# A change to a kernel

A Trainium2 kernel in raw Bass. Each change is traced through the code before it is run; then its result is given, and at the end why.

## The inputs

From the reference program:

~~~python
kernel_name = 'mk_conv_attn_hybrid_d2_conv_nchw256_r4_57004c'
~~~

The reference program's inputs, by name, type and shape:

~~~text
x: float32 [8, 64, 56, 56]
L0_conv_weight: float32 [64, 576]
L1_attn_Wq: float32 [64, 64]
L1_attn_bq: float32 [64]
L1_attn_Wk: float32 [64, 64]
L1_attn_bk: float32 [64]
L1_attn_Wv: float32 [64, 64]
L1_attn_bv: float32 [64]
L1_ffn_gate_w: float32 [64, 16]
L1_ffn_gate_b: float32 [16]
L1_ffn_w1: float32 [16, 64, 128]
L1_ffn_w2: float32 [16, 64, 128]
L1_ffn_w3: float32 [16, 128, 64]
~~~

## The kernel

This version passes the check below. Parts that the changes do not touch are left out, as marked.

~~~python
import concourse.bass as bass
from concourse import mybir
from contextlib import ExitStack
f32 = mybir.dt.float32
f32r = mybir.dt.float32r
i32 = mybir.dt.int32
u32 = mybir.dt.uint32
ALU = mybir.AluOpType
ACT = mybir.ActivationFunctionType
AX = mybir.AxisListType
BATCHES, CHANNELS, SIDE = 8, 64, 56
TOKENS = SIDE * SIDE
ROWS = 8
CHUNK = ROWS * SIDE
CHUNKS = TOKENS // CHUNK
ALL = BATCHES * CHUNKS
TILE = 112
PER = CHUNK // TILE
# ... lines 19 to 26 left out
PAIRS = SLICE // 2
# ... lines 28 to 31 left out
def most_tiles(chunks):
    return -(-TOP * chunks * CHUNK // SLOTS) + EXPERTS - 1
class Group:
    def __init__(self, image, first, chunks, tile, size):
# ... lines 36 to 39 left out
        self.part = slice(first * PER, (first + chunks) * PER)
        self.tiles = chunks * PER
        self.routed_at, self.room = self.end, tile + 2 * self.pairs
LONE_PAIRS = 4
GROUPS = [Group(image, 0, CHUNKS, 0, PAIRS) for image in range(BATCHES - 1)]
GROUPS.append(Group(BATCHES - 1, 0, FIRST_PART, 0, LONE_PAIRS))
GROUPS.append(Group(BATCHES - 1, FIRST_PART, CHUNKS - FIRST_PART, 2 * GROUPS[-1].pairs, LONE_PAIRS))
GROUP_SLICES = [(g, k, pairs) for g, group in enumerate(GROUPS) for k, pairs in enumerate(group.slices)]
SLICES = len(GROUP_SLICES)
SLICES_BEFORE = [sum(len(group.slices) for group in GROUPS[:g]) for g in range(len(GROUPS) + 1)]
LONE, DOUBLE = SLICES_BEFORE[BATCHES - 1], SLICES_BEFORE[BATCHES - 2]
SORTED_ROOM = [max(group.tile + 2 * group.pairs for group in GROUPS if group.image % 2 == p) for p in range(2)]
assert SORTED_MOST == most_tiles(CHUNKS)
def group_of(m):
    return next(g for g, group in enumerate(GROUPS) if m < group.end)
def fx_buffer(e):
    return (e - DOUBLE) % 2 if e >= DOUBLE else 0
def fx_loads(e, part):
    return sum(1 for k in range(e + 1) if fx_buffer(k) == fx_buffer(e) and GROUP_SLICES[k][2] > FX_PARTS[part][0])
OCOLS = CHANNELS + 1
XN2S = CHUNKS + 1
GN_EPS, LN_EPS = 1e-5, 1e-5
ROWS_MOVED = 16 * TOP * PER
assert SLICE % 2 == 0 and TOKENS % CHUNK == 0
LAG = {"pre": -CHUNKS, "post": 1, "experts": CHUNKS + 4}
SCATTERED_TO = (0, 0, 9, 19, PER * CHUNKS)
COMBINES = {4: ((1, 0),), 5: ((0, 1), (1, 2)), 6: ((0, 3), (1, 4)), 8: ((0, 5), (1, 6))}
COMBINES_LAST = {4: ((1, 0),), 5: ((0, 1), (1, 2)), 6: ((0, 3), (1, 4)), 7: ((0, 5),), 8: ((0, 6),)}
GATHERS = {4: (0, 1), 5: (2, 3), 6: (4, 5), 7: (6,)}
NORM2_AT, NORM1_AT, RSTD_AT = 6, 12, 18
MOVES_AT = {4: (13, 16, 19, 22), 8: (1, 4, 8, 12, 15, 17, 19, 21), 9: (1, 4, 8, 11, 13, 15, 17, 19, 21),
            10: (0, 2, 4, 8, 12, 14, 16, 18, 20, 22)}
MOVES_AT_STORED = (4, 8, 12, 14, 16, 18, 20, 22)
COMBINE_AT, COMBINED_AT = (4, 18, 21), (6, 21, 23)
LATE = ALL + 5
LATE_CHUNK = ALL - 2 * CHUNKS
TURN = LONE + LAG["experts"]
EXPERTS_END = SLICES + LAG["experts"]
CODES_AT = {CHUNKS * (g + 1) + 3: g for g in range(BATCHES - 1)}
CODES_AT.update({GROUPS[-2].routed_at + 1: BATCHES - 1, TURN: BATCHES})
SCATTERS_LAST = {GROUPS[-2].routed_at + 1: (0, 1), GROUPS[-2].routed_at + 2: (2, 3), ALL: (4, 5, 6)}
LAST = LATE + 2 * CHUNKS - 1
# ... lines 82 to 88 stand in the diff
PICK_STEPS_ROUTED = [(16, "picked"), (17, "compared"), (17, "gate_exp"), (18, "gates")]
EXPERT_STEPS = sorted(
    (3 + 4 * g + at, order, name, g) for g in range(PAIRS) for at, order, name in
    ((0, 1, "fx"), (1, 3, "hidden"), (2, 4, "gated"), (4, 0, "turn"), (min(6, 21 - 4 * g), 5, "down")))
QUERIES, QUERIES_LOW = 4, 3
TOKS = CHUNKS + 2
# ... lines 95 to 101 stand in the diff
KEY_TILES = -(-TOKENS // 128)
COMBINE_AT_LAST, COMBINED_AT_LAST = (KEY_TILES, KEY_TILES + 3), (KEY_TILES + 2, KEY_TILES + 5)
GIVING = TILES - KEY_TILES
OWN = PER - GIVING
GIVEN = 128 - TILE
FILLED = GIVING * TILE // GIVEN
# ... lines 108 to 113 stand in the diff
    return BOTH + CHUNKS * (n % CHUNKS % 2 == 0)
def passes_before(n):
    return sum(passes(k) for k in range(n))
def early(n):
    return (4, 1, 5, 1, 5, 1, 5)[n % CHUNKS] if 2 <= n < ALL else 0
def maximum_of(n, m):
    if n == 0:
        return divmod(m, FULL + 1)
    many = FULL * (CHUNKS - 1)
    if m < many or passes(n) == BOTH:
        return m // FULL, m % FULL
    return (m - many, FULL) if m < many + CHUNKS - 1 else (CHUNKS - 1, m - many - CHUNKS + 1)
def queries_of(n, j):
    c = n % CHUNKS
    first = c % QUERIES * CHUNK + j * WIDE + (CHUNK - FULL * WIDE) * (c % 2)
    return slice(first, first + (CHUNK - FULL * WIDE if c == CHUNKS - 1 and j == FULL else WIDE))
def wait_apart(engine, sem, value):
    if value > 0:
        engine.wait_ge(sem, value)
        engine.nop(nofuse=True)
def wait_past(engine, sem, value):
    if value > 0:
        engine.wait_ge(sem, value)
# ... lines 137 to 140 left out
        self.engine, self.sem, self.start, self.count = engine, sem, start, 0
    def __call__(self, instruction, apart=False):
# ... lines 143 to 145 left out
class At:
    def __init__(self, u, c):
        self.u, self.c, self.static = u, c, isinstance(c, int)
        self.n = CHUNKS * u + c
        self.attends = 0 <= u < BATCHES
        self.beside = self.n < ALL
        self.ahead = self.attends and not (u == BATCHES - 1 and self.static and c == CHUNKS - 1)
        self.asks = self.attends and self.n + 2 < ALL
        self.routes = next((g for g, group in enumerate(GROUPS) if group.routed_at == self.n), None)
# ... lines 155 to 160 left out
    def active(self, stage):
        if stage == "stats":
            return 0 <= self.u + 2 < BATCHES
        return 0 <= self.n - LAG[stage] < (SLICES if stage == "experts" else ALL)
    def scatters(self):
        if self.n in SCATTERS_LAST:
            first = CHUNKS * (BATCHES - 1)
            return [(first + c, j) for c in SCATTERS_LAST[self.n] for j in range(PER)]
        if not 0 <= self.u - 1 < BATCHES - 1 or self.c + 1 >= len(SCATTERED_TO):
# ... lines 170 to 172 left out
    def gathers(self):
        if self.n >= ALL:
            return [k for _, k in At(*divmod(self.n + 1, CHUNKS)).combines()]
        return [CHUNKS * image + c for image, place in ((self.u - 3, self.c + CHUNKS), (self.u - 2, self.c))
                if 0 <= image < BATCHES - 2 for c in GATHERS.get(place, ())]
    def combines(self):
        if self.n >= LATE:
            return [(2, ALL - 2 * CHUNKS + self.n - LATE)] if self.n <= LAST else []
        for image, place in ((self.u - 3, self.c + CHUNKS), (self.u - 2, self.c)):
            table = COMBINES_LAST if image == BATCHES - 3 else COMBINES
            if place in table and 0 <= image < BATCHES - 2:
# ... lines 184 to 208 left out
    def combined_before(self):
        return sum(len(At(*divmod(n, CHUNKS)).combines()) for n in range(self.n))
    def batch(self, stage):
        return GROUPS[self.group()].image if stage == "experts" else (self.n - LAG[stage]) // CHUNKS
    def group(self):
        return GROUP_SLICES[self.index("experts")][0]
    def slice_tile(self):
        return GROUPS[self.group()].tile + GROUP_SLICES[self.index("experts")][1] * 2 * GROUPS[self.group()].size
    def pair_count(self):
        return GROUP_SLICES[self.index("experts")][2]
    def pairs_before(self):
        return sum(pairs for _, _, pairs in GROUP_SLICES[:self.index("experts")])
# ... lines 221 to 224 left out
def steps_of(at):
    return STEPS + (KEY_STEPS_SOON if at.c == CHUNKS - 1 or at.routes is not None else KEY_STEPS)
def pick_steps(at):
    before = At(*divmod(at.n - 1, CHUNKS))
    out = [(step, name, before) for step, name in PICK_STEPS if before.active("post") and before.routes is None]
    return out + [(step, name, at) for step, name in PICK_STEPS_ROUTED if at.active("post") and at.routes is not None]
# ... lines 231 to 255 left out
def build(nc, x, conv_w, wq, bq, wk, bk, wv, bv, gate_w, gate_b, w1, w2, w3, out):
# ... lines 257 to 264 left out
    with ctx:
# ... lines 266 to 270 left out
        pair_mean = sb("pair_mean", [128, 128])
        before = sb("before", [TILE, TILE])
# ... lines 273 to 278 left out
        not_first = {n: sb(f"not_first{n}", [TILE, EXPERTS * n]) for n in sorted({group.tiles for group in GROUPS})}
# ... lines 280 to 292 left out
        x_st = sb("x_st", [128, CHUNK // 2])
        gn_stats = sb("gn_stats", [128, CHUNKS, 6])
        gn_mv = sb("gn_mv", [128, 2])
        gn_mean, gn_d, gn_q, gn_e, gn_var, gn_rstd, gn_bias = [
            sb(f"gn_{n}", [128, 1]) for n in ("mean", "d", "q", "e", "var", "rstd", "bias")]
        xh = sb("xh", [128, 2, ROWS + 1, SIDE])
        x_now = sb("x_now", [128, 2, CHUNK // 2])
        xg = sb("xg", [128, ROWS + 1, PAD])
        x_conv = sb("x_conv", [128, CHUNK // 2])
# ... lines 302 to 311 left out
        q_a = sb("q_a", [128, QUERIES, CHUNK], f32r)
        q_b = sb("q_b", [128, QUERIES_LOW, CHUNK], f32r)
        prob = [sb(f"prob{i}", [128, CHUNK]) for i in range(PROBS)]
        max_part = [sb(f"max_part{p}", [WIDE, FULL + 1, CHUNKS]) for p in range(2)]
        max_neg = sb("max_neg", [WIDE, 2 * FULL + 1])
        z_s = sb("z_s", [128, CHUNK])
# ... lines 318 to 320 left out
        xn2T = sb("xn2T", [128, CHUNK])
# ... lines 322 to 354 left out
        first_image = [spare[c // 4][:, c % 4 * (CHUNK // 2):(c % 4 + 1) * (CHUNK // 2)] for c in range(CHUNKS)]
# ... lines 356 to 358 left out
        out_s = sb("out_s", [CHANNELS, CHUNK])
# ... lines 360 to 363 left out
        ps_y = pb("ps_y", [128, 512])
        ps_z = pb("ps_z", [128, 512])
        names = """weights_in conv_w_in w12_in w_twice wt_done wt_ready aug_link aug_ready qk_prod_done qk_hi_ready qk_ready consts pool_chain
            w12_link w12_ready image_in0 image_in1 image_in2 image_in3 image_in4 image_in5 image_in6 w3_in x_st_in stats_done gn_link gn_mean_ready gn_mean_done gn_dev_ready gn_var_done
            gn_var_ready gn_rstd_ready gn_scale_ready xh_in0 xh_in1 xg_ready border_ready
# ... lines 369 to 373 left out
            gate_ready picks_ready total_done total_ready rank_done rank_ready rt_link slots_ready experts_ready
# ... lines 375 to 379 left out
        def cols(c):
            return bass.ds(c * CHUNK, CHUNK)
        def tiles(c):
            return bass.ds(c * PER, PER)
        def tokens_of(n):
            return slice(n % TOKS * PER, (n % TOKS + 1) * PER)
        def key_tiles(p):
            return k_a[p][:].rearrange("p (t k) -> p t k", k=128)
        def keys_of(p, c):
            k = key_tiles(p)
            if c < CHUNKS - 1:
                return [(0, CHUNK, k[:, c * PER:(c + 1) * PER, 0:TILE])]
            own = OWN * TILE
            return [(0, own, k[:, KEY_TILES - OWN:KEY_TILES, 0:TILE]), (own, CHUNK, k[:, 0:FILLED, TILE:128])]
        def wide(ap, shape):
            return ap.to_broadcast(shape)
        def half_of(c, half):
            return bass.ds(c * CHUNK + half * (CHUNK // 2), CHUNK // 2)
        def halo(at, half):
            return slice(1 if at.c == 0 and half == 0 else 0, ROWS if at.c == CHUNKS - 1 and half == 1 else ROWS + 1)
# ... lines 400 to 402 left out
        def _(sp):
# ... lines 404 to 417 left out
            def load_slice(at, part):
# ... lines 419 to 426 left out
                if part == 0:
                    for parity in range(2):
                        wait_apart(sp, s[f"scattered{parity}"], moved(GROUPS[nxt.group()].end, parity))
                if e > DOUBLE:
                    wait_apart(sp, s["s_done"], (BATCHES - 1) * CHUNKS * KEY_TILES)
# ... lines 432 to 469 left out
            def body(at, following=None):
                if at.active("stats"):
# ... lines 472 to 479 left out
                if at.active("post"):
                    r = at.index("post")
# ... lines 482 to 524 left out
            for n in range(LAST + 1):
                at, nxt = [At(*divmod(m, CHUNKS)) for m in (n, n + 2)]
                body(at, (nxt.u + 1, nxt.c) if nxt.u + 1 < BATCHES else None)
            sp.wait_ge(s["stored"], 16 * ALL)
        @block.gpsimd
        def _(pool):
# ... lines 531 to 535 left out
            chain(g.memset(pair_mean[:], 0.25))
            pm = pair_mean[:].rearrange("p (j k) -> p j k", k=2)
# ... lines 538 to 541 left out
            for half in range(2):
                mine, other = slice(64 * half, 64 * half + 64), slice(64 - 64 * half, 128 - 64 * half)
                chain(g.tensor_copy(pair_mean[mine, other], pair_mean[mine, mine]))
# ... lines 545 to 601 left out
            def gather(k, j):
# ... lines 603 to 606 left out
                for m in range(TOP):
                    g.indirect_dma_start(
                        out=got[k % 2][m][:, j, :], out_offset=None, in_=sorted_y[b % 2][0:GROUPS[group_of(k)].room * SLOTS],
# ... lines 610 to 619 left out
            def norm2(at):
                wait_apart(pool, s["ln2_link"], (at.index("post") + 1) * 3)
                g.tensor_tensor(ln2_s[:, 1, :], ln2_s[:, 0, :], minus_half[0:TILE, :], ALU.pow).then_inc(s["r_rstd"], 1)
            def group_rstd(b):
                wait_apart(pool, s["gn_var_ready"], b + 1)
                g.tensor_tensor(gn_rstd[:], gn_var[:], minus_half[:, 0:1], ALU.pow).then_inc(s["gn_rstd_ready"], 1)
            def body(at):
# ... lines 627 to 629 left out
                if at.active("post"):
# ... lines 631 to 633 left out
                if at.active("stats") and at.c == CHUNKS - 1:
# ... lines 635 to 666 left out
        def _(act):
            a = nc.scalar
            def normed(at):
# ... lines 670 to 673 left out
                parts = [(slice(64 * half, 64 * half + 64), halo(at, half)) for half in range(2)] \
                    if at.c in (0, CHUNKS - 1) else [(slice(0, 128), slice(0, ROWS + 1))]
# ... lines 676 to 679 left out
            def tokens(at):
# ... lines 681 to 684 left out
                a.activation(tok[:, tokens_of(n), :].rearrange("p (h j) c -> p h j c", h=2),
                             ps_y[0:TILE, 0:PER * CHANNELS].rearrange("p (j h c) -> p h j c", j=2, h=2), ACT.Copy)\
                    .then_inc(s["tok_ready"], 1)
            def turned(at):
                n = at.index("pre")
                act.wait_ge(s["xt_done"], n + 1)
                for first, last, to in keys_of(at.batch("pre") % 2, at.c):
                    done = a.activation(to, ps_y[:, first:last].rearrange("p (t k) -> p t k", k=to.shape[2]), ACT.Copy)
                done.then_inc(s["k_ready"], 1)
            def turned2(at):
                r = at.index("post")
                act.wait_ge(s["r_t_done"], r + 1)
                wait_past(act, s["logit_done"], r)
                a.activation(xn2T[:], ps_y[:, 0:CHUNK], ACT.Copy).then_inc(s["r_t_ready"], 1)
            def gate_exp(at):
                r = at.index("post")
# ... lines 701 to 703 left out
            def combined(k):
                act.wait_ge(s["c_t_done"], k + 1)
                wait_past(act, s["stored"], k * 16)
                a.activation(out_s[:], ps_y[0:CHANNELS, 0:CHUNK], ACT.Copy).then_inc(s["out_ready"], 1)
# ... lines 708 to 737 left out
            events = {"normed": normed, "tokens": tokens, "turned": turned, "turned2": turned2}
            def next_queries(n):
                act.wait_ge(s["q_done"], n + 1)
                a.activation(q_a[:, n % CHUNKS % QUERIES, :], ps_y[:, 0:CHUNK], ACT.Copy)\
                    .then_inc(s["qa_ready"], 1)
            def next_shift(n):
                wait_apart(act, s["shiftT_done"], n + 1)
                a.activation(q_a[0:1, n % CHUNKS % QUERIES, :], ps_y[0:1, 0:CHUNK], ACT.Copy)\
                    .then_inc(s["shift_ready"], 1)
            def body(at):
                experts = expert_steps(at)
                for i in range(at.steps()):
                    if at.attends:
                        act.wait_ge(s["s_done"], at.n * KEY_TILES + (i + 1))
                        a.activation(prob[(at.n * KEY_TILES + i) % PROBS][:], ps_s[(at.n * KEY_TILES + i) % 2][:, 0:CHUNK], ACT.Exp).then_inc(s["p_ready"], 1)
                    if i == Z_AFTER and at.active("post"):
                        act.wait_ge(s["pv_done"], (at.index("post") + 1) * KEY_TILES)
                        wait_past(act, s["outp_done"], at.index("post"))
                        a.activation(z_s[:], ps_o[:, 0:CHUNK], ACT.Copy).then_inc(s["z_ready"], 1)
# ... lines 757 to 798 left out
        def _(dve):
# ... lines 800 to 811 left out
            def spread(link, source, which, ln_s):
                for j in range(PER):
                    last = v.bn_stats(ln_st[:, which, j, :], source[:, j, :])
                link(last)
                for j in range(PER):
                    last = v.bn_aggr(ln_mv[:, which, j, :], ln_st[:, which, j, :])
                link(last)
                v.tensor_scalar(ln_s[:, 0, :], ln_mv[:, which, :, 1], LN_EPS, None, ALU.add).then_inc(link.sem, 1)
            def normal(out, source, which, j, ln_s):
                return v.tensor_scalar(out, source, ln_mv[:, which, j, 0:1], ln_s[:, 1, j:j + 1], ALU.subtract, ALU.mult)
            def stats(at):
                n = at.n + 2 * CHUNKS
                if at.u == -2:
                    for c in range(CHUNKS):
                        dve.wait_ge(s[f"image_in{c}"], 32)
                        v.bn_stats(gn_stats[:, c, :], first_image[c]).then_inc(s["stats_done"], 1)
                else:
                    dve.wait_ge(s["x_st_in"], (n - CHUNKS + 1) * 32)
                    v.bn_stats(gn_stats[:, bass.ds(at.c, 1), :].rearrange("p a b -> p (a b)"), x_st[:]).then_inc(s["stats_done"], 1)
                if not (at.static and at.c == CHUNKS - 1):
                    return
                b = at.u + 2
                wait_apart(dve, s["stats_done"], (b + 1) * CHUNKS)
                v.bn_aggr(gn_mv[:], gn_stats[:].rearrange("p a b -> p (a b)")).then_inc(s["gn_mean_ready"], 1)
# ... lines 836 to 848 stand in the diff
                link(v.tensor_tensor(gn_q[:], gn_mean[:], gn_rstd[:], ALU.mult))
                v.tensor_scalar(gn_bias[:], gn_q[:], -1.0, None, ALU.mult).then_inc(s["gn_scale_ready"], 1)
            def border(at):
                n = at.index("pre")
                if at.c in (0, CHUNKS - 1):
                    wait_past(dve, s["conv_done"], n)
                    edge = xg[0:64, 0:1, :] if at.c == 0 else xg[64:128, ROWS:ROWS + 1, :]
                    v.memset(edge, 0.0).then_inc(s["border_ready"], 1)
            def conv(at):
                n = at.index("pre")
                dve.wait_ge(s["conv_done"], n + 1)
                wait_past(dve, s["tt_done"], n)
                v.tensor_tensor(x_conv[:], ps_z[:, 0:CHUNK // 2], x_now[:, n % 2, :], ALU.add)\
                    .then_inc(s["xconv_ready"], 1)
            def norm1(at):
                n = at.index("pre")
                dve.wait_ge(s["tok_ready"], n + 1)
                spread(Link(dve, s["ln_link"], n * 3), tok[:, tokens_of(n), :], 0, ln_s)
            def apply1(at):
                n, p = at.index("pre"), at.batch("pre") % 2
                link = Link(dve, s["xn_link"], n * 2)
                dve.wait_ge(s["ln_rstd"], n + 1)
                if at.c < CHUNKS - 1:
                    parts = [(slice(0, PER), v_s[p][0:TILE, tiles(at.c), KEYS])]
                else:
                    parts = [(slice(0, OWN), v_s[p][0:TILE, KEY_TILES - OWN:KEY_TILES, KEYS]),
                             (slice(OWN, PER), v_give[:, :, KEYS])]
# ... lines 876 to 887 left out
            def next_queries(n):
                dve.wait_ge(s["qa_ready"], n + 1)
                v.tensor_tensor(q_b[:, n % QUERIES_LOW, :], ps_y[:, 0:CHUNK], q_a[:, n % CHUNKS % QUERIES, :].bitcast(f32), ALU.subtract)\
                    .then_inc(s["q_ready"], 1)
            def reduces(n, which):
                for m in which:
# ... lines 894 to 896 left out
                    v.tensor_reduce(max_part[n % 2][0:here.stop - here.start, j, kb:kb + 1],
                                    ps_m[(passes_before(n) + m) % 2][0:here.stop - here.start, 0:CHUNK], AX.X, ALU.max).then_inc(s["max_red"], 1)
            def max_total(n):
# ... lines 900 to 905 left out
                else:
                    last = slice(0, CHUNK - FULL * WIDE)
                    v.tensor_reduce(max_neg[last, FULL:FULL + 1], max_part[n % 2][last, FULL:FULL + 1, :], AX.X, ALU.max, negate=True)
                    v.tensor_reduce(max_neg[:, 0:FULL], max_part[n % 2][:, 0:FULL, :], AX.X, ALU.max, negate=True).then_inc(s["maxneg_ready"], 1)
            def attended(at):
                r = at.index("post")
                dve.wait_ge(s["outp_done"], r + 1)
                wait_past(dve, s["t_out_dma"], r * 16)
                o = ps_y[0:TILE, 0:PER * OCOLS].rearrange("p (t c) -> p t c", c=OCOLS)
                v.reciprocal(row_inv[:], o[:, :, CHANNELS]).then_inc(s["o_link"], 1)
                dve.wait_ge(s["o_link"], r + 1)
                for j in range(PER):
                    last = v.scalar_tensor_tensor(
                        out=t_now[:, j, :], in0=o[:, j, 0:CHANNELS], scalar=row_inv[:, j:j + 1],
                        in1=tok[:, r % TOKS * PER + j, :],
                        op0=ALU.mult, op1=ALU.add)
                last.then_inc(s["o_used"], 1)
            def norm2(at):
                r = at.index("post")
                dve.wait_ge(s["o_used"], r + 1)
                spread(Link(dve, s["ln2_link"], r * 3), t_now, 1, ln2_s)
            def apply2(at):
                r = at.index("post")
# ... lines 929 to 938 left out
            def logits(at):
                r = at.index("post")
                dve.wait_ge(s["logit_done"], r + 1)
                link = Link(dve, s["r_link"], r * 4)
                v.tensor_tensor(logit[:], ps_y[0:TILE, 0:PER * EXPERTS].rearrange("p (t e) -> p t e", e=EXPERTS),
                                gate_bb[:].unsqueeze(1).to_broadcast([TILE, PER, EXPERTS]), ALU.add)\
# ... lines 945 to 949 left out
            def picked(at):
                link = Link(dve, s["r_link"], at.index("post") * 4 + 1)
# ... lines 952 to 955 left out
            def compared(at):
                here, link = tiles(at.chunk("post")), Link(dve, s["r_link"], at.index("post") * 4 + 2)
# ... lines 958 to 963 left out
            def gates_of(at):
                r, b, here = at.index("post"), at.batch("post"), tiles(at.chunk("post"))
                link = Link(dve, s["gates_link"], r * 2)
                dve.wait_ge(s["gate_e_ready"], r + 1)
                link(v.tensor_scalar(gate_d[:], gate_e[:], 1.0, None, ALU.add))
# ... lines 969 to 972 left out
            def by_expert(b, at):
                tiles = GROUPS[b].tiles
                return at[:].rearrange("p e t -> p (e t)")[:, 0:EXPERTS * tiles].rearrange("p (e t) -> p e t", t=tiles)
            def route_pick(b):
                group = GROUPS[b]
                wait_past(dve, s["gate_ready"], group.end)
                v.tensor_tensor(by_expert(b, picks), pick1[:, :, group.part], pick2[:, :, group.part], ALU.add)\
                    .then_inc(s["picks_ready"], 1)
            def route_total(b, link):
                dve.wait_ge(s["total_done"], b + 1)
                v.tensor_copy(flat_part(b, in_tile), ps_y[0:TILE, 0:EXPERTS * GROUPS[b].tiles]).then_inc(s["total_ready"], 1)
                dve.wait_ge(s["total_ready"], b + 1)
            def flat_part(b, at):
                return at[:].rearrange("p e t -> p (e t)")[:, 0:EXPERTS * GROUPS[b].tiles]
            def route_rank(b, link):
                tiles = GROUPS[b].tiles
                link(v.tensor_tensor_scan(flat_part(b, upto), not_first[tiles][:], flat_part(b, in_tile), 0.0, ALU.mult, ALU.add))
                link(v.tensor_scalar(total_i[:], by_expert(b, upto)[:, :, tiles - 1], float(SLOTS - 1), None, ALU.add))
                link(v.tensor_tensor(flat_part(b, upto), flat_part(b, upto), flat_part(b, in_tile), ALU.subtract))
                dve.wait_ge(s["rank_done"], b + 1)
                v.tensor_tensor(flat_part(b, upto), flat_part(b, upto), ps_y[0:TILE, 0:EXPERTS * tiles], ALU.add).then_inc(s["rank_ready"], 1)
                dve.wait_ge(s["rank_ready"], b + 1)
            def route_runs(b, link):
# ... lines 996 to 998 left out
                link(v.tensor_tensor_scan(run_end[:], ones[:, 0:EXPERTS], padded[:], 0.0, ALU.mult, ALU.add))
                link(v.tensor_tensor(run_start[:], run_end[:], padded[:], ALU.subtract))
            def route_start(b, link):
                link(v.tensor_tensor(by_expert(b, upto), by_expert(b, upto),
                                     run_start[:].unsqueeze(2).to_broadcast([TILE, EXPERTS, GROUPS[b].tiles]), ALU.add))
            def route_slot(b, link, m):
                here = GROUPS[b].part
                link(v.tensor_tensor(by_expert(b, picks), (pick1, pick2)[m][:, :, here], by_expert(b, upto), ALU.mult))
                link(v.tensor_reduce(slot_f[:, m, here], by_expert(b, picks).rearrange("p e t -> p t e"), AX.X, ALU.add))
            def route_slots(b, link):
                group = GROUPS[b]
                to, found = slot[:, group.image % 4, :, group.part], slot_f[:, :, group.part]
                last = v.tensor_scalar(to, found, float(group.tile * SLOTS), None, ALU.add) if group.tile else v.tensor_copy(to, found)
                last.then_inc(s["slots_ready"], 1)
                dve.wait_ge(s["slots_ready"], b + 1)
            def route_experts(b, link, part):
                share = SORTED_TILES // 5
                these = slice(part * share, (part + 1) * share)
# ... lines 1017 to 1019 left out
                link(v.tensor_reduce(tile_expert_f[:, these], ended, AX.X, ALU.add))
                if part == 4:
                    link(v.tensor_scalar(tile_expert_f[:], tile_expert_f[:], float(EXPERTS - 1), None, ALU.min))
                    size = 2 * GROUPS[b].size
                    link(v.tensor_tensor(digits[:, :, 0:size], tile_expert_f[:, 0:CHUNKS * size].rearrange("p (a b) -> p a b", b=size),
                                         digit[:, 0:size].unsqueeze(1).to_broadcast([TILE, CHUNKS, size]), ALU.mult))
                    for m, (first, last) in enumerate(FX_PARTS):
                        one = v.tensor_reduce(code_f[:, :, m], digits[:, :, 2 * first:min(2 * last, size)], AX.X, ALU.add)
                    link(one)
                    v.tensor_copy(codes[:, b % 4, :, :], code_f[:]).then_inc(s["experts_ready"], 1)
            def expert(at, name, pair):
                f = at.pairs_before() + pair
                if name == "gated":
                    dve.wait_ge(s["th_ready"], f + 1)
                    both = (ps_x if at.beside else ps_s[f % 2])[:].rearrange("p (t m h) -> p t m h", t=2, m=2)
                    v.scalar_tensor_tensor(out=up[:], in0=th[:], scalar=1.0, in1=both[:, :, 0, :],
                                           op0=ALU.add, op1=ALU.mult).then_inc(s["f_link"], 1)
# ... lines 1037 to 1039 left out
            def combine(k):
# ... lines 1041 to 1049 left out
                link(v.tensor_tensor(first[:], first[:], second[:], ALU.add))
                wait_past(dve, s["c_t_done"], k)
                v.tensor_tensor(t_out[:, :, 0:CHANNELS], tc[k % 2][:], first[:], ALU.add).then_inc(s["c_ready"], 1)
            events = {"normed": border, "convolved": conv, "norm1": norm1,
                      "apply1": apply1, "residual": attended, "norm2": norm2, "apply2": apply2,
                      "logits": logits, "stats": stats, "deviation": last_of_image(deviation), "scale": last_of_image(scale), "offset": last_of_image(offset)}
            pick_events = {"picked": picked, "compared": compared, "gates": gates_of}
            def body(at):
                b, coded = at.routes, CODES_AT.get(at.n)
                routes = b is not None
# ... lines 1060 to 1064 left out
                for i in range(at.steps()):
                    for n, m in maxima_at[i] if at.ahead else ():
                        reduces(n, (m,))
                    for step, stage, name in steps_of(at):
                        if step == i and name in events and at.active(stage):
                            events[name](at)
                    for step, name, mine in pick_steps(at):
                        if step == i and name in pick_events:
                            pick_events[name](mine)
                    for place, k in at.combines():
                        if i == at.combine_at(place):
                            combine(k)
                    for step, name, mine, pair in experts:
                        if step == i:
                            expert(mine, name, pair)
                    if i in codes_at:
                        route_experts(coded, codes_link, codes_at[i])
                    if i == 3 and 1 <= at.n <= EXPERTS // 2:
                        expert_weights(at.n - 1)
                    if i == at.ask_at + 1 and at.asks:
                        next_queries(at.n + 2)
                    if i == at.max_to and at.ahead:
# ... lines 1087 to 1104 stand in the diff
            deviation(0)
            dve.wait_ge(s["conv_w_in"], 16 * 2)
            taps = raw_w[:, 0:TAPS * CHANNELS].rearrange("p (c k) -> p k c", k=TAPS)
            twice = tok[0:CHANNELS].rearrange("p t c -> p (t c)")[:, 0:6 * 128].rearrange("p (g k b c) -> p g k b c", g=2, k=KERNEL, b=2)
            for m in range(TAPS):
                row, at_col = m // KERNEL, m % KERNEL
                v.tensor_copy(twice[:, row // 2, at_col, 1 if row else 0, :], taps[0:CHANNELS, m, :])
            v.memset(twice[:, 1, :, 0, :], 0.0).then_inc(s["w_twice"], 1)
            scale(0)
            offset(0)
            dve.wait_ge(s["wt_done"], 1)
            v.tensor_copy(wT[:].rearrange("p g k c -> p (g k c)"), ps_x[:, 0:6 * CHANNELS]).then_inc(s["wt_ready"], 1)
            dve.wait_ge(s["weights_in"], 16 * 10)
            dve.wait_ge(s["consts"], 2)
            minus = lambda m, many: raw_a[:, m, 0:1].to_broadcast([CHANNELS, many])
            for twin in range(2):
                v.tensor_tensor(wq_a[:, twin, KEYS], raw_a[:, 0, KEYS], minus(0, CHANNELS - 1), ALU.subtract)
                v.tensor_tensor(wk_a[:, twin, KEYS], raw_a[:, 1, KEYS], minus(1, CHANNELS - 1), ALU.subtract)
                last = v.tensor_tensor(wv_a[:, twin, KEYS], raw_a[:, 2, KEYS], minus(2, CHANNELS - 1), ALU.subtract)
            last.then_inc(s["aug_ready"], 1)
            dve.wait_ge(s["qk_prod_done"], 1)
            v.tensor_copy(w_out[:, 0:CHANNELS], ps_y[:, 128:128 + CHANNELS])
            v.tensor_scalar(qk_hi[:], ps_y[:, 0:128], 0.125, None, ALU.mult).then_inc(s["qk_hi_ready"], 1)
            dve.wait_ge(s["qk_hi_ready"], 1)
            v.scalar_tensor_tensor(out=qk_lo[:], in0=ps_y[:, 0:128], scalar=0.125, in1=qk_hi[:].bitcast(f32),
                                   op0=ALU.mult, op1=ALU.subtract).then_inc(s["qk_ready"], 1)
            for place in range(CHUNKS + 1):
# ... lines 1132 to 1145 left out
                if place < CHUNKS:
                    stats(LEADS[place])
            deviation(1)
# ... lines 1149 to 1155 left out
        def _(pe):
# ... lines 1157 to 1177 left out
            def shift(n):
                pe.wait_ge(s["maxneg_ready"], n + 1)
                part = CHUNK - FULL * WIDE
                full = [(j, slice(0, WIDE)) for j in range(FULL)]
                tiles = [(FULL, slice(WIDE - part, WIDE))] + [(FULL + 1 + j, here) for j, here in full] if n % CHUNKS % 2 \
                    else full + [(FULL, slice(0, part))]
                first = 0
                for j, here in tiles:
                    many = here.stop - here.start
                    last = t.transpose(ps_y[:, first:first + many], max_neg[here, j:j + 1].to_broadcast([many, 128]), ident[here, here])
                    first += many
                last.then_inc(s["shiftT_done"], 1)
            def scores(at, i):
# ... lines 1191 to 1197 left out
                keys, high, low = slice(i * 128, (i + 1) * 128), q_a[:, at.c % QUERIES, :], q_b[:, at.n % QUERIES_LOW, :]
                t.matmul(ps_s[t_of % 2][:, 0:CHUNK], k_a[p][:, keys], high, start=True, stop=False)
                t.matmul(ps_s[t_of % 2][:, 0:CHUNK], k_a[p][:, keys], low, start=False, stop=True).then_inc(s["s_done"], 1)
            def weigh(n, u, first, many=GROUP):
# ... lines 1202 to 1204 left out
                for i in range(first, KEY_TILES if first == LAST_GROUP else first + many):
                    pe.wait_ge(s["p_ready"], n * KEY_TILES + (i + 1))
                    side = 64 * (i % 2)
                    t.matmul(ps_o[side:side + CHANNELS, 0:CHUNK], v_s[u % 2][:, i, :], prob[(n * KEY_TILES + i) % PROBS][:],
                             start=(i < 2), stop=(i >= KEY_TILES - 2)).then_inc(s["pv_done"], 1)
            class Bank:
                def __init__(self):
                    self.readers = []
                def take(self, *readers):
                    for name, count in self.readers:
                        wait_apart(pe, s[name], count)
                    self.readers = list(readers)
            bank_x, bank_y, bank_z, bank_turn, bank_down = Bank(), Bank(), Bank(), Bank(), Bank()
            bank_h = [Bank(), Bank()]
            def conv(at):
                n = at.index("pre")
                bank_z.take(("xconv_ready", n + 1))
                pe.wait_ge(s["xg_ready"], n + 1)
                wait_past(pe, s["border_ready"], edges(n))
                for down in range(2):
                    for k in range(KERNEL):
                        for half in range(2):
                            top = down + half * (ROWS // 2)
                            last = t.matmul(ps_z[64 * half:64 * half + 64, 0:CHUNK // 2], wT[:, down, k, :],
# ... lines 1229 to 1231 left out
            def tokens(at):
                n = at.index("pre")
                bank_y.take(("tok_ready", n + 1))
                wait_apart(pe, s["xconv_ready"], n + 1)
                for j in range(2):
                    last = t.transpose(ps_y[0:TILE, j * 128:(j + 1) * 128], x_conv[:, j * TILE:(j + 1) * TILE], ident[:])
                last.then_inc(s["tt_done"], 1)
            def turned(at):
                n = at.index("pre")
                bank_y.take(("k_ready", n + 1))
                pe.wait_ge(s["xn_ready"], n + 1)
                for j in range(PER):
                    last = t.transpose(ps_y[:, j * TILE:(j + 1) * TILE],
# ... lines 1245 to 1247 left out
            def queries(n, u, c):
                bank_y.take(("q_ready", n + 1))
                pe.wait_ge(s["k_ready"], n + 1)
                for first, last, keys in keys_of(u % 2, c):
                    t.matmul(ps_y[:, first:last], qk_hi[:], keys, start=True, stop=False)
                    done = t.matmul(ps_y[:, first:last], qk_lo[:], keys, start=False, stop=True)
                done.then_inc(s["q_done"], 1)
            def attended(at):
                r = at.index("post")
                bank_y.take(("o_used", r + 1))
                pe.wait_ge(s["z_ready"], r + 1)
                for j in range(PER):
                    last = t.matmul(ps_y[0:TILE, j * OCOLS:(j + 1) * OCOLS], z_s[:, j * TILE:(j + 1) * TILE], w_out[:],
                                    start=True, stop=True)
                last.then_inc(s["outp_done"], 1)
            def turned2(at):
                r = at.index("post")
                bank_y.take(("r_t_ready", r + 1))
                wait_apart(pe, s["r_xn_ready"], r + 1)
                for j in range(PER):
                    last = t.transpose(ps_y[:, j * TILE:(j + 1) * TILE], xn2[:, r % XN2S * PER + j, :, :].bitcast(f32).rearrange("p a c -> p (a c)"), ident[0:TILE, 0:TILE])
                last.then_inc(s["r_t_done"], 1)
            def gate(at):
                r = at.index("post")
                bank_y.take(("logit_used", r + 1))
                for j in range(PER):
                    last = t.matmul(ps_y[0:TILE, j * EXPERTS:(j + 1) * EXPERTS], xn2T[:, j * TILE:(j + 1) * TILE],
                                    gate_s[:], start=True, stop=True)
                last.then_inc(s["logit_done"], 1)
            def combined(k):
                bank_y.take(("out_ready", k + 1))
                wait_apart(pe, s["c_ready"], k + 1)
                for j in range(PER):
                    last = t.transpose(ps_y[:, j * TILE:(j + 1) * TILE], t_out[:, j, :], ident[0:TILE, 0:TILE])
                last.then_inc(s["c_t_done"], 1)
# ... lines 1283 to 1296 stand in the diff
            def route_total(b):
                bank_y.take(("total_ready", b + 1))
                pe.wait_ge(s["picks_ready"], b + 1)
                routed(b, ones).then_inc(s["total_done"], 1)
            def route_rank(b):
                bank_y.take(("rank_ready", b + 1))
                routed(b, before).then_inc(s["rank_done"], 1)
            codes_of, weights = {}, {}
            def weights_of(at, pair, j):
                e = at.index("experts")
                part = int(pair >= FX_PARTS[1][0])
                first, last = FX_PARTS[part]
                if pair == first and j == 0:
                    if part == 0:
                        pe.wait_ge(s["experts_ready"], at.group() + 1)
                    codes_of[e, part] = pe.value_load(
                        codes[0:1, at.group() % 4, bass.ds(at.chunk("experts"), 1), part:part + 1]
                        .rearrange("p a b -> p (a b)"), min_val=0, max_val=EXPERTS ** (2 * (last - first)) - 1)
                expert_of = bass.ds((codes_of[e, part] >> ((2 * (pair - first) + j) * DIGIT)) & (EXPERTS - 1), 1)
                mine = [w[:, expert_of, :].rearrange("p a b -> p (a b)") for w in (w12[0], w12[1], w3s)]
                for w in mine:
                    pe.lower_ap_or_imm(w)
                weights[at.pairs_before() + pair, j] = mine
            def expert(at, name, pair):
                f = at.pairs_before() + pair
                if name == "fx":
# ... lines 1323 to 1329 left out
                    bank_z.take(("fxT_ready", f + 1))
# ... lines 1331 to 1337 left out
                elif name == "hidden":
                    (bank_x if at.beside else bank_h[f % 2]).take(("hid_ready", f + 1))
# ... lines 1340 to 1345 left out
                elif name == "turn":
                    (bank_x if at.beside else bank_turn).take(("ht_ready", f + 1))
# ... lines 1348 to 1350 left out
                                           ident[:])
                    last.then_inc(s["ht_done"], 1)
                elif name == "down":
                    (bank_z if at.beside else bank_down).take(("fy_ready", f + 1))
                    pe.wait_ge(s["ht_ready"], f + 1)
                    for j in range(2):
                        last = t.matmul((ps_z if at.beside else ps_m[1])[:, j * CHANNELS:(j + 1) * CHANNELS], hidT[:, j * SLOTS:(j + 1) * SLOTS],
                                        weights[f, j][2], start=True, stop=True)
                    last.then_inc(s["y_done"], 1)
            events = {"tokens": tokens, "turned": turned,
                      "attended": attended, "turned2": turned2, "gate": gate, "mean": mean,
                      "variance": variance}
            def body(at):
                pre, post = (at.index(n) for n in ("pre", "post"))
                if at.n <= ALL:
                    bank_x.readers = [("ht_ready", at.pairs_before())]
                    bank_z.readers = [("fy_ready", at.pairs_before()), ("xconv_ready", pre)]
                if at.n == ALL:
                    for bank in bank_h:
                        bank.readers = [("p_ready", ALL * KEY_TILES)]
                    for bank in (bank_turn, bank_down):
# ... lines 1372 to 1379 stand in the diff
                for i in range(at.steps()):
                    if at.attends:
                        scores(at, i)
                    now = maxima_at[i] if at.ahead else ()
                    for n, m in now[0:1]:
                        maxima(n, n // CHUNKS, (m,))
                    first = i - 1 - GROUP
                    if i % GROUP == 1 and 0 <= first < LAST_GROUP and at.attends:
                        weigh(at.n, at.u, first)
                    if i == 1 and at.active("post"):
                        weigh(at.index("post"), at.batch("post"), LAST_GROUP)
                    if i == CONV_AT and at.active("pre"):
                        conv(at)
                    if i % 4 == 1 and at.beside and at.active("experts") and i // 4 < at.pair_count():
                        for j in range(2):
                            weights_of(at, i // 4, j)
                    for n, m in now[1:]:
                        maxima(n, n // CHUNKS, (m,))
                    if i == at.ask_at and at.asks:
                        queries(at.n + 2, *divmod(at.n + 2, CHUNKS))
                    for step, stage, name in steps_of(at):
                        if step == i and name in events and at.active(stage):
                            events[name](at)
                    for place, k in at.combines():
                        if i == at.combined_at(place):
                            combined(k)
                    for step, name, mine, pair in experts:
                        if step == i:
                            expert(mine, name, pair)
# ... lines 1409 to 1417 stand in the diff
            twice = tok[0:CHANNELS].rearrange("p t c -> p (t c)")
            pe.wait_ge(s["w_twice"], 1)
            for m in range(6):
                last = t.transpose(ps_x[:, m * CHANNELS:(m + 1) * CHANNELS], twice[:, m * 128:(m + 1) * 128],
                                   ident[0:CHANNELS, 0:CHANNELS])
            last.then_inc(s["wt_done"], 1)
            bank_y.take()
            pe.wait_ge(s["aug_ready"], 1)
            t.matmul(ps_y[:, 0:128], wq_a[:].rearrange("p a c -> p (a c)"), wk_a[:].rearrange("p a c -> p (a c)"),
                     start=True, stop=True)
            t.transpose(ps_y[:, 128:128 + CHANNELS], wv_a[:].rearrange("p a c -> p (a c)"), ident[0:CHANNELS, 0:CHANNELS])\
                .then_inc(s["qk_prod_done"], 1)
            pe.wait_ge(s["wt_ready"], 1)
            pe.wait_ge(s["qk_ready"], 1)
            for place in range(CHUNKS + 1):
                block = range(PER * (place - 2), PER * (place - 1)) if place >= 2 else ()
                maxima(0, 0, block[0:3])
                if place < CHUNKS:
                    conv(LEADS[place])
                if place >= 1:
# ... lines 1438 to 1443 left out
            mean(LEADS[-1])
            variance(LEADS[-1])
            maxima(0, 0, range(TILES - PER, TILES))
            bank_y.take()
            shift(0)
            iterations(body)
def max_passes(at):
    mine = [(at.n + 1, m) for m in range(early(at.n + 1), passes(at.n + 1))]
    many, ahead = len(mine), early(at.n + 2)
    if at.c == 0 or at.routes is not None:
        counts = [2 if i in TWICE_ROUTED else 1 for i in range(many - len(TWICE_ROUTED))] + ahead * [1]
    elif many <= at.max_to - 1:
        counts = many * [1] + ahead * [1]
    else:
        twice = TWICE[:many - at.max_to]
        counts = [2 if i in twice else 1 for i in range(at.max_to)] + [ahead // 4, (ahead + 2) // 3 - ahead // 4, ahead // 2]
    mine += [(at.n + 2, m) for m in range(ahead)]
    assert sum(counts) == len(mine) and len(counts) <= KEY_TILES, (at.n, counts, len(mine))
# ... lines 1462 to 1467 left out
def kernel(**inputs):
# ... lines 1469 to 1477 left out
    args.append(nc.dram_tensor("out_x", (BATCHES, CHANNELS, SIDE, SIDE), f32, kind="ExternalOutput").ap())
    build(nc, *args)
    return run_bass_kernel_spmd(nc, [arrays], core_ids=[0]).results[0]["out_x"]
~~~

## The check

Each version is built for the chip and then run in the instruction-level simulator with its race detector on. The run must end, and the outputs must be finite and agree with the reference within bounds. A version can fail by a data race, a semaphore race, a deadlock, NaN or inf, wrong values, a read of memory that it has not written, or a refusal by the build. The simulator fills memory that was never written with NaN and refuses most reads of bytes that still belong to an earlier tile.

## Change 1, to the kernel above

~~~diff
--- before.py
+++ after.py
@@ -82,7 +82,7 @@
 CONV_AT = 5
 STEPS = [(4, "pre", "normed"), (4, "post", "attended"), (4, "post", "residual"), (5, "post", "norm2"),
          (5, "pre", "convolved"), (7, "pre", "tokens"), (9, "post", "apply2"), (10, "stats", "stats"), (11, "pre", "norm1"),
-         (11, "post", "turned2"), (12, "post", "gate"), (13, "post", "logits"), (13, "stats", "mean"), (15, "stats", "deviation"),
+         (11, "post", "turned2"), (12, "post", "gate"), (13, "post", "logits"), (13, "stats", "mean"), (14, "stats", "deviation"),
          (16, "stats", "variance"), (17, "stats", "scale"), (21, "stats", "offset")]
 KEY_STEPS, KEY_STEPS_SOON = [(17, "pre", "apply1"), (20, "pre", "turned")], [(14, "pre", "apply1"), (17, "pre", "turned")]
 PICK_STEPS = [(1, "picked"), (1, "compared"), (2, "gate_exp"), (3, "gates")]
@@ -95,7 +95,7 @@
 KEYS = slice(1, CHANNELS)
 MAX_TO, MAX_TO_FEW = 22, 21
 ASK_AT = 8
-TWICE, TWICE_ROUTED = (8, 7), (2, 3, 8, 12, 14)
+TWICE, TWICE_ROUTED = (8, 7), (2, 8, 12, 14)
 GROUP = 4
 Z_AFTER = 2
 PROBS = 7
@@ -108,6 +108,7 @@
 LAST_GROUP = KEY_TILES // GROUP * GROUP - GROUP
 assert 0 < GIVING < PER and FILLED <= KEY_TILES - OWN
 WIDE = 128
+GROUP_MEAN, GROUP_VAR = slice(CHUNK, CHUNK + 1), slice(CHUNK + 1, CHUNK + 2)
 FULL = CHUNK // WIDE
 BOTH = FULL * CHUNKS
 def passes(n):
@@ -836,13 +837,13 @@
             def deviation(b):
                 link = Link(dve, s["gn_link"], b * 4)
                 dve.wait_ge(s["gn_mean_done"], b + 1)
-                link(v.tensor_copy(gn_mean[:], ps_y[:, 0:1]))
+                link(v.tensor_copy(gn_mean[:], ps_y[:, GROUP_MEAN]))
                 link(v.tensor_tensor(gn_d[:], gn_mv[:, 0:1], gn_mean[:], ALU.subtract))
                 link(v.tensor_tensor(gn_q[:], gn_d[:], gn_d[:], ALU.mult))
                 v.tensor_tensor(gn_e[:], gn_mv[:, 1:2], gn_q[:], ALU.add).then_inc(s["gn_dev_ready"], 1)
             def scale(b):
                 dve.wait_ge(s["gn_var_done"], b + 1)
-                v.tensor_scalar(gn_var[:], ps_y[:, 1:2], GN_EPS, None, ALU.add).then_inc(s["gn_var_ready"], 1)
+                v.tensor_scalar(gn_var[:], ps_y[:, GROUP_VAR], GN_EPS, None, ALU.add).then_inc(s["gn_var_ready"], 1)
             def offset(b):
                 link = Link(dve, s["gn_link"], b * 4 + 3)
                 dve.wait_ge(s["gn_rstd_ready"], b + 1)
@@ -1087,18 +1088,17 @@
                         max_total(at.n + 1)
                     if routes and i == 18:
                         route_pick(b)
-                    if routes and i == 19:
+                    if routes and i == 20:
                         route_total(b, link)
-                    if routes and i == 20:
+                    if routes and i == 21:
                         route_rank(b, link)
-                    if routes and i == 21:
+                    if routes and i == 22:
                         route_runs(b, link)
                         route_start(b, link)
-                    if routes and i == 22:
+                    if routes and i == 23:
                         route_slot(b, link, 0)
-                    if routes and i == 23:
+                    if routes and i == 24:
                         route_slot(b, link, 1)
-                    if routes and i == 24:
                         route_slots(b, link)
                 assert not routes or link.count == 12, link.count
             stats(FIRST)
@@ -1283,14 +1283,14 @@
             def mean(at):
                 if at.static and at.c == CHUNKS - 1:
                     b = at.u + 2
-                    bank_y.take(("gn_var_ready", b + 1))
+                    wait_past(pe, s["gn_var_ready"], b)
                     pe.wait_ge(s["gn_mean_ready"], b + 1)
-                    t.matmul(ps_y[:, 0:1], pair_mean[:], gn_mv[:, 0:1], start=True, stop=True).then_inc(s["gn_mean_done"], 1)
+                    t.matmul(ps_y[:, GROUP_MEAN], pair_mean[:], gn_mv[:, 0:1], start=True, stop=True).then_inc(s["gn_mean_done"], 1)
             def variance(at):
                 if at.static and at.c == CHUNKS - 1:
                     b = at.u + 2
                     pe.wait_ge(s["gn_dev_ready"], b + 1)
-                    t.matmul(ps_y[:, 1:2], pair_mean[:], gn_e[:], start=True, stop=True).then_inc(s["gn_var_done"], 1)
+                    t.matmul(ps_y[:, GROUP_VAR], pair_mean[:], gn_e[:], start=True, stop=True).then_inc(s["gn_var_done"], 1)
             def routed(b, weights):
                 many = EXPERTS * GROUPS[b].tiles
                 return t.matmul(ps_y[0:TILE, 0:many], weights[:], picks[:].rearrange("p e t -> p (e t)")[:, 0:many], start=True, stop=True)
@@ -1372,8 +1372,7 @@
                         bank.readers = [("max_red", passes_before(ALL))]
                 bank_y.readers = [] if at.attends and at.c else \
                     [("k_ready", pre), ("logit_used", post), ("out_ready", at.combined_before()),
-                     ("rank_ready", sum(group.routed_at < at.n for group in GROUPS)),
-                     ("gn_var_ready", min(max(at.u + 2, 0), BATCHES))]
+                     ("rank_ready", sum(group.routed_at < at.n for group in GROUPS))]
                 routes = at.routes is not None
                 maxima_at = max_passes(at) if at.ahead else ()
                 experts = expert_steps(at)
@@ -1409,9 +1408,9 @@
                     if i == at.max_to + 1 and at.ahead:
                         bank_y.take()
                         shift(at.n + 1)
-                    if routes and i == 19:
+                    if routes and i == 20:
                         route_total(at.routes)
-                    if routes and i == 20:
+                    if routes and i == 21:
                         route_rank(at.routes)
             mean(FIRST)
             variance(FIRST)
~~~

### Trace

1. Hunks in order.
   - `STEPS`: "deviation" moves from step 15 to 14.
   - `TWICE_ROUTED` loses its entry 3, which changes the schedule of maxima passes.
   - New `GROUP_MEAN` and `GROUP_VAR` slices, one column each at `CHUNK` and `CHUNK + 1`.
   - `deviation` and `scale` on the Vector engine read `ps_y` through those slices.
   - DVE routing: total 19 to 20, rank 20 to 21, runs and start 21 to 22, slot 0 22 to 23, slot 1 joins slots at 24.
   - PE `mean`: `bank_y.take(("gn_var_ready", b + 1))` becomes `wait_past(pe, s["gn_var_ready"], b)`. `mean` and `variance` write the new columns.
   - `bank_y.readers` at the body start loses `gn_var_ready`.
   - PE routing: total 19 to 20, rank 20 to 21.

2. Column legality. `CHUNK` is 8 * 56 = 448, so the slices are 448:449 and 449:450. `ps_y` is `[128, 512]` fp32, exactly one 2 KiB bank, so both lie inside it. `CHUNK` is defined before the new line, and neither name appears elsewhere in the printed code.

3. Byte overlap with other tenants of `ps_y`. `turned`, `queries`, `turned2` and `combined` use 0:448; `tokens` 0:256; `attended` 4 * 65 = 260 columns. `routed` writes at most EXPERTS * 28. The masks with `EXPERTS - 1` imply a power of two, and a 512-column output allows at most 16, so it ends by column 448. No other printed writer touches 448 or 449.

4. Accumulation bits. Does `start=True` in `mean` break an open group? It clears bits over the whole bank. The only `ps_y` accumulation is in `queries`, whose `start=True, stop=False` and `start=False, stop=True` matmuls are adjacent on PE. `mean` and `variance` are separate events and cannot fall between them. Their own reads are of data, which bit clearing leaves alone.

5. Reuse of the two columns. For b = 0, `wait_past` does nothing and no earlier reader exists. For b = 1, it waits for `gn_var_ready` at 1, incremented by `scale(0)`, which follows `deviation(0)`'s read through `gn_mean_done`, `gn_dev_ready` and `gn_var_done`. The last, b = 7, waits for 7. Same-byte reuse is ordered.

6. Deviation at 14. PE `mean` is at 13 and needs `gn_mean_ready` from DVE step 10. DVE step 14 waits for `gn_mean_done`, and variance at PE step 16 needs `gn_dev_ready`. The chain moves forward, with no cycle.

7. Maxima counts. At c = 0, n = 7: `passes(8)` = 21, `early(8)` = 1, many = 20. Counts cover 16 places with four twos (2, 8, 12, 14), sum 20, plus `early(9)` = 5: 21 entries against 25, sum 25. At n = 0: many = 21, 17 places with four twos, sum 21, plus 5. `SCATTERS_LAST` places (0,1), (2,3) after the first part and leaves (4,5,6), so that part is four chunks and is routed at n = 46. There `passes(47)` = 21, early 1, many 20, again 16 places. Own passes end by step 16, before `MAX_TO_FEW` 21 or `MAX_TO` 22. Any extra assertion in lines 1462 to 1467 is not visible.

8. Routing shift. PE `shift` sits at `max_to + 1`. The choice of `max_to` is in left-out lines, but the two constants give 22 or 23. `route_rank` at 21 still precedes it, and `shift`'s `bank_y.take()` waits for `rank_ready`. At n = 46 a `combined` can fall at 21 on PE; it takes the bank after `total_ready`, and `route_rank` then takes it after `out_ready`. DVE keeps the order total, rank, runs, start, slot 0, slot 1, slots, so `link.count` stays 12. In an attending body step 24 is the last of 25.

9. What went with the removed `take`? `take` waited for every listed reader of the bank before PE wrote it. In a static c = 6 body, PE at step 12 runs `gate`, whose `take(("logit_used", r + 1))` registers the DVE reader, then increments `logit_done`. At step 13 PE runs `scores`, then `mean`. The old `mean` waited for `logit_used`; the new one waits for `gn_var_ready` >= b and `gn_mean_ready` >= b + 1.

10. Does either wait order the logits read? `gn_mean_ready` comes from `bn_aggr` in `stats`, DVE step 10. `logits` at DVE step 13 reads `ps_y[0:TILE, 0:PER * EXPERTS]` after that increment. `gn_var_ready` at b belongs to the previous image. The `scores` dependencies printed run to ACT through the probabilities, not to this DVE read. So the PE write of column 448 over all 128 partitions and the DVE read of the low columns are unordered. They share a bank and quadrants.

11. Are disjoint columns enough? The Trainium skill's PSUM page says that a TensorE write and a VectorE read of one bank and quadrant collide at any address in it, raise an error, and can return wrong data; guarding goes by bank and quadrant. The new columns remove the byte overlap but not this conflict.

12. Other end of the sequence. At c = 6 `KEY_STEPS_SOON` puts `turned` at PE step 17, after variance at 16. Formerly its `take` waited for `gn_var_ready`, b + 1. Now the readers are still those of `gate`, so it waits for `logit_used` and `xn_ready`, the latter from `apply1` at DVE step 14. DVE `scale` at step 17 reads column 449 after `gn_var_done`, while PE may write `ps_y[:, 0:448]`. ACT `turned`'s copy of `ps_y` is also unordered with the `scale` read. This is a second unguarded window per image.

13. Weighing. Bytes, accumulation, counts, columns and routing order hold. The fault is that `mean`, and later `turned`, no longer wait for readers of the same PSUM bank; the first steady meeting is `mean` at step 13 against `logits`. The remaining doubt is whether the detector judges PSUM by bank or by bytes alone, since by bytes all accesses are ordered. The forecast is a data race of the PSUM bank kind.

Verdict before the run: it fails with a data race (chance of passing: 36 in 100).

### Result

The version failed with a data race.

~~~text
PsumBankConflict: PSUM bank conflict (core 0): Activation READ(ps_y) and the earlier PE WRITE(ps_y) both use PSUM bank 6, partitions 0-31, and nothing orders them: the earlier instruction is PE instruction #165 and engine Activation is only synchronized with PE instructions through #163.
Prior Instruction I-25241 :  PE Matmult wait:S[gn_mean_ready]>=2 out=[dt.float32@ps_y_set+448:[[512, 128], [1, 1]]] in=[dt.float32@gn_mv_set:[[2, 128], [1, 1]], dt.float32@pair_mean_set:[[128, 128], [1, 128]]] start_tensor_calc=True stop_tensor_calc=True tile_size=(128, 128) tile_position=(0, 0)  update:S[gn_mean_done]++1
Current Instruction I-7205 : ACT Activation wait:S[xt_done]>=7 out=[dt.float32r@k_a0_set+3072:[[3200, 128], [1, 112]]] in=[dt.float32@ps_y_set:[[512, 128], [1, 112]], 0, 1, 0] func=ActivationFunctionType.Copy 
~~~

## Trying a fix

Steps 9 to 12 found it: `mean` skips the bank's readers. Here PE #165 is `mean(LEADS[-1])`, b = 1, column 448; the reader is Activation's `turned`, n = 6 (`xt_done` 7), synchronized through #163. Restore `take` and the `gn_var_ready` reader; separate columns cannot guard one bank.

~~~diff
--- before.py
+++ after.py
@@ -1284,5 +1284,5 @@
                 if at.static and at.c == CHUNKS - 1:
                     b = at.u + 2
-                    wait_past(pe, s["gn_var_ready"], b)
+                    bank_y.take(("gn_var_ready", b + 1))
                     pe.wait_ge(s["gn_mean_ready"], b + 1)
                     t.matmul(ps_y[:, GROUP_MEAN], pair_mean[:], gn_mv[:, 0:1], start=True, stop=True).then_inc(s["gn_mean_done"], 1)
@@ -1373,5 +1373,6 @@
                 bank_y.readers = [] if at.attends and at.c else \
                     [("k_ready", pre), ("logit_used", post), ("out_ready", at.combined_before()),
-                     ("rank_ready", sum(group.routed_at < at.n for group in GROUPS))]
+                     ("rank_ready", sum(group.routed_at < at.n for group in GROUPS)),
+                     ("gn_var_ready", min(max(at.u + 2, 0), BATCHES))]
                 routes = at.routes is not None
                 maxima_at = max_passes(at) if at.ahead else ()
~~~

`mean` again waits for `k_ready` or `logit_used`, and the next tenant waits for `scale`. No printed event takes `ps_y` between `mean` at 13 and `variance` at 16, so the hold closes no cycle, and deviation at 14 follows logits at 13. The new columns stay. What remains is the routing at 20 to 24 and the thinner `TWICE_ROUTED`, whose orders were traced as sound though some neighbouring lines are left out. Chance of passing: 87 in 100.

The patched version passed the check.

The run confirms that the restored order ends the conflict and that the kept columns, counts and routing steps pass together; the patched version was not run on a chip. The patch cures the fault. It gives up the freedom of `mean` to run beside other readers of the bank, so the separate columns no longer free `mean` from any wait. Both places that dropped the wait are mended.

## Why change 1 failed

The deciding rule comes from the Trainium skill's PSUM page: a bank is guarded by bank × quadrant, not by address. Before the change, `turned` registered its Activation reader in `bank_y`, and the `take` in `mean` waited for it before PE wrote the bank.

The result on a chip could be wrong: the skill page gives `PSUM_COLLISION` and wrong data for such a TensorE write beside a ScalarE read (not run).

The trace in hindsight. Steps 9 to 11 decided it: the removed `take` carried waits for other readers of the bank, and disjoint columns do not replace them. One placement is false: steps 7 and 8 put the routing of the last image's first part at n = 46. `routed_at` is `self.end`, and `GROUPS[-2]` belongs to image 7, whose chunks begin at 49, so with four chunks it is n = 53. The numbers hold there too: `passes(54)` = 21, `early(54)` = 1, `early(55)` = 5, and a `combined` can fall at 21. The trace placed the first steady meeting at `mean` against `logits`; the reported pair is in the prelude, a pair that the trace did not examine. Step 13's doubt is settled: the detector judges by bank. The failing run stopped before it could show the window of step 12, `turned`'s write against the `scale` read; the patched version closes it, because `mean` registers `gn_var_ready` and `turned` takes it. Left-out lines touched step 7 (further assertions) and step 8 (`max_to`); the pass of the patched version, which keeps those hunks, settles both for the check. Step 3's bound on EXPERTS and step 7's four chunks in the first part were inferred.

To carry over. When a PSUM tenant moves to unused columns of the same bank and drops its bank wait, list every reader that the wait covered, in the prelude calls as well as the loop body, and see whether something else orders each of them. Do the same for the tenant's own readers, which later writers of the bank waited for. Disjoint columns alone do not make a TensorE write and another engine's access safe where both use one bank and quadrant and nothing orders them.
